# A change to a kernel

A Trainium2 kernel in raw Bass. Each change is traced through the code before it is run; then its result is given, and at the end why.

## The inputs

The reference program's inputs, by name, type and shape:

~~~text
x: float32 [32, 3, 224, 224]
txt: float32 [32, 77, 512]
L0_tok_w: float32 [512, 768]
L0_tok_b: float32 [512]
L0_attn_W_qkv: float32 [512, 1024]
L0_attn_W_proj: float32 [512, 512]
L0_attn_b_proj: float32 [512]
L0_ffn_gfc1_w: float32 [512, 512]
L0_ffn_gfc1_b: float32 [512]
L0_ffn_gfc2_w: float32 [8, 512]
L0_ffn_gfc2_b: float32 [8]
L0_ffn_W1: float32 [2048, 512]
L0_ffn_b1: float32 [2048]
L0_ffn_W2: float32 [512, 2048]
L0_ffn_b2: float32 [512]
L0_ffn_ln_g: float32 [512]
L0_ffn_ln_b: float32 [512]
L0_ffn_tv_W1: float32 [8, 2048, 512]
L0_ffn_tv_b1: float32 [8, 2048]
L0_ffn_tv_W2: float32 [8, 512, 2048]
L0_ffn_tv_b2: float32 [8, 512]
L0_ffn_tv_ln_g: float32 [8, 512]
L0_ffn_tv_ln_b: float32 [8, 512]
~~~

## The kernel

This version passes the check below. Parts that the changes do not touch are left out, as marked.

~~~python
from contextlib import ExitStack
import concourse.bass as bass
from concourse import mybir
F32 = mybir.dt.float32
F32R = mybir.dt.float32r
ALU = mybir.AluOpType
ACT = mybir.ActivationFunctionType
AX = mybir.AxisListType
P = 128
PATCH = 16
ALPHA = 100.0
ATTN_EPS = 1e-10
# ... lines 13 to 16 left out
class Chain:
    def __init__(self, eng, sem, turn=0, per_turn=0):
        self.eng, self.sem, self.turn, self.per_turn, self.n = eng, sem, turn, per_turn, 0
    def done(self, ins):
        ins.then_inc(self.sem, 1)
        self.n += 1
    def settle(self):
        self.eng.wait_ge(self.sem, self.turn * self.per_turn + self.n)
    def end(self):
        assert self.n == self.per_turn, (self.n, self.per_turn)
def stand(eng, idle):
    eng.sem_inc(idle, 1)
def early_fusion(nc, x, txt, tok_w, tok_b, w_qkv, w_proj, b_proj, gfc1_w, gfc1_b, gfc2_w, gfc2_b,
                 W1, b1, W2, b2, ln_g, ln_b, tv_W1, tv_b1, tv_W2, tv_b2, tv_ln_g, tv_ln_b, out):
    B, C, IMG, _ = x.shape
    HP = IMG // PATCH
    NPATCH = HP * HP
    S = NPATCH + txt.shape[1]
    SE = S + S % 2
    D = tok_w.shape[0]
    DC = D // P
    HEADS, HD = 8, 64
    E, F, _ = tv_W1.shape
    CI = C * PATCH
    HALF = HP // 2
    TILES = [(0, HALF * HP), (HALF * HP, HALF * HP), (NPATCH, S - NPATCH)]
    NT = len(TILES)
    CHUNKS = F // P
    GROUPS = B // GROUP
    TURNS = B // 2
    def scratch(name, shape, dtype=F32):
        return nc.dram_tensor(name, shape, dtype, kind="Internal").ap()
    h2_dram = scratch("h2_scratch", (B, S, D))
    x2_dram = scratch("x2_scratch", (B, P, 2, DC, SE))
    gh_dram = scratch("gh_scratch", (B, P, DC))
# ... lines 52 to 56 left out
    with ExitStack() as whole:
        in_use = []
        def sem(name):
            in_use.append(nc.alloc_semaphore(name))
            return in_use[-1]
# ... lines 62 to 65 left out
        def pair(name):
            return [sem(f"{name}{p}") for p in range(2)]
        ps = whole.enter_context(nc.psum_tensor("ps", [P, 8, 512], F32))
        ident = whole.enter_context(nc.sbuf_tensor("ident", [P, P], F32))
# ... lines 70 to 73 left out
def prepare_and_attend(env):
    (nc, sem, pair, end_phase, ps, ident, norm_gain, x, txt, tok_w, tok_b, w_qkv, w_proj, b_proj, gfc1_w, gfc1_b,
     W1, W2, ln_g, ln_b, tv_ln_g, tv_ln_b, h2_dram, x2_dram, gh_dram, w1_dram, w2_dram) = [env[k] for k in (
         "nc sem pair end_phase ps ident norm_gain x txt tok_w tok_b w_qkv w_proj b_proj gfc1_w gfc1_b "
         "W1 W2 ln_g ln_b tv_ln_g tv_ln_b h2_dram x2_dram gh_dram w1_dram w2_dram").split()]
    S, SE, D, DC, HEADS, HD, E, F, CI, HP, HALF, TILES, NT, TURNS, C, IMG = [env[k] for k in (
        "S SE D DC HEADS HD E F CI HP HALF TILES NT TURNS C IMG").split()]
    PAIRS_J = PATCH // 2
    HA = HD + 1
    with ExitStack() as scope:
        def sb(name, shape, dt=F32):
            return scope.enter_context(nc.sbuf_tensor(name, shape, dt))
        tok_wT = sb("tok_wT", [2 * CI, PAIRS_J, D])
        tok_bias = sb("tok_bias", [P, D])
        proj_bias = sb("proj_bias", [P, D])
        norm_bias = sb("norm_bias", [P, D])
        gate_bias = sb("gate_bias", [P, DC])
        ones = sb("ones", [P, P])
        wq = sb("wq", [P, 2, DC, D], F32R)
        wv = sb("wv", [P, 2, DC, D], F32R)
        wp = sb("wp", [P, 2, DC, D], F32R)
        wg = sb("wg", [P, 2, DC, D], F32R)
        with ExitStack() as inner:
            def sbi(name, shape, dt=F32):
                return inner.enter_context(nc.sbuf_tensor(name, shape, dt))
# ... lines 99 to 115 left out
            with nc.Block() as block:
# ... lines 117 to 159 left out
                def _(act):
# ... lines 161 to 163 left out
                    for n, (src, dst, k) in enumerate(pieces):
# ... lines 165 to 167 left out
                        nc.scalar.copy(base_high[:], raw_base[:]).then_inc(base_h, 1)
                        act.wait_ge(base_split, n + 1)
                        act.dma_start(flat(dst[0], k), base_high[:].bitcast(F32)).then_inc(base_out, 16)
                        act.dma_start(flat(dst[1], k), base_low[:].bitcast(F32)).then_inc(base_out, 16)
                @block.vector
                def _(dve):
# ... lines 174 to 179 left out
                    for ec in range(DC):
                        dve.tensor_copy(tok_perm[:, ec, :, :],
                                        raw_tok[:, ec, :].rearrange("p (ci j) -> p j ci", j=PATCH)).then_inc(perm_ready, 1)
                    for dc in range(DC):
                        dve.wait_ge(prep_pe, PAIRS_J + dc + 1)
                        split([wg[:, k, dc, :] for k in range(2)], ps[:, dc, :])
                    dve.wait_ge(ld_qkv, 16)
                    for dc in range(DC):
                        for kv, w in enumerate((wq, wv)):
                            cols = raw_qkv[:, dc, :].rearrange("p (d kv h) -> p kv h d", kv=2, h=HEADS)[:, kv]
# ... lines 190 to 193 left out
                    for own, loaded in ((norm_gain, ld_tvg), (norm_bias, ld_tvb)):
                        dve.wait_ge(loaded, 16)
                        for e in range(1, E):
                            mine.settle()
                            mine.done(dve.tensor_tensor(tv_norm[:, 0, :], tv_norm[:, 0, :], tv_norm[:, e, :], ALU.add))
                        mine.settle()
                        mine.done(dve.scalar_tensor_tensor(tv_norm[:, 0, :], own[:], -float(E), tv_norm[:, 0, :],
                                                           ALU.mult, ALU.add))
                        mine.settle()
                        dve.scalar_tensor_tensor(own[:], tv_norm[:, 0, :], LN_MERGE, own[:], ALU.mult,
                                                 ALU.add).then_inc(tv_used, 1)
                    for n in range(len(pieces)):
                        dve.wait_ge(base_h, n + 1)
                        dve.tensor_tensor(base_low[:], raw_base[:], base_high[:].bitcast(F32),
                                          ALU.subtract).then_inc(base_split, 1)
        end_phase()
        patches = [sb(f"patches{t}", [2 * CI, HALF, IMG]) for t in range(2)]
# ... lines 211 to 223 stand in the diff
        std = [sb(f"std{p}", [P, NT]) for p in range(2)]
        rstd = [sb(f"rstd{p}", [P, NT]) for p in range(2)]
        norm2 = [sb(f"norm2_{p}", [P, NT]) for p in range(2)]
        top = [sb(f"top{p}", [P, 1]) for p in range(2)]
        top_all = [sb(f"top_all{p}", [P, 1]) for p in range(2)]
        qsq = [sb(f"qsq{p}", [P, NT, HEADS]) for p in range(2)]
        root_a = [sb(f"root_a{p}", [P, HEADS]) for p in range(2)]
        root_b = [sb(f"root_b{p}", [P, 1]) for p in range(2)]
        inv = [sb(f"inv{p}", [P, HEADS]) for p in range(2)]
# ... lines 233 to 259 stand in the diff
                    for shift in range(2):
                        for c in range(C):
                            at = shift * CI + c * PATCH
                            sp.dma_start(patches[t][at:at + PATCH, :, 0:IMG - shift],
# ... lines 264 to 497 stand in the diff
                        mine.settle()
                        stand(dve, idle)
                        for t, (at, n) in enumerate(TILES):
# ... lines 501 to 552 stand in the diff
                        mine.done(dve.reciprocal(inv[p][:], inv[p][:]))
                        mine.settle()
                        mine.done(dve.tensor_scalar(exp_scale[p][:], inv[p][:], 2.0 * ALPHA, None, ALU.mult))
                        mine.done(dve.tensor_scalar(neg_scale[p][:], inv[p][:], -ALPHA, None, ALU.mult))
                        mine.settle()
# ... lines 558 to 605 stand in the diff
         "nc sem pair end_phase ps ident norm_gain gfc2_w gfc2_b b1 b2 tv_W1 tv_b1 tv_W2 tv_b2 out "
         "h2_dram x2_dram gh_dram w1_dram w2_dram gate_dram bias1_dram bias2_dram").split()]
    S, SE, D, DC, E, F, B, TILES, NT, CHUNKS, GROUPS = [env[k] for k in (
        "S SE D DC E F B TILES NT CHUNKS GROUPS").split()]
    MERGE_BANKS = 8
    QUARTERS = 4
    J1 = P // STRIPE // QUARTERS
    J2 = D // STRIPE // QUARTERS
    with ExitStack() as scope:
        def sb(name, shape, dt=F32):
            return scope.enter_context(nc.sbuf_tensor(name, shape, dt))
        pick1 = sb("pick1", [P, STRIPE, GROUP], F32R)
        pick2 = sb("pick2", [P, STRIPE, GROUP], F32R)
        with ExitStack() as inner:
            def sbi(name, shape, dt=F32):
                return inner.enter_context(nc.sbuf_tensor(name, shape, dt))
# ... lines 622 to 629 left out
            tokens = sbi("tokens", [1, B])
# ... lines 631 to 643 left out
            mix_ld, gh_ld, mix_dve, mix_pe, mix_out = sem("mix_ld"), sem("gh_ld"), sem("mix_dve"), sem("mix_pe"), sem("mix_out")
            reps_ready, gates_ready, mix_ready = sem("reps_ready"), sem("gates_ready"), sem("mix_ready")
            with nc.Block() as block:
                @block.sync
                def _(sp):
                    with nc.allow_non_contiguous_dma(reason="gate sums and biases, once"):
                        sp.dma_start(raw_gfc2[:], gfc2_w).then_inc(mix_ld, 16)
                        sp.dma_start(gate_row[:], gfc2_b.rearrange("(a e) -> a e", a=1)).then_inc(mix_ld, 16)
                        sp.dma_start(hidden[:], gh_dram.rearrange("b p m -> p b m")).then_inc(gh_ld, 16)
# ... lines 653 to 684 left out
                def _(dve):
# ... lines 686 to 690 left out
                    for m in range(DC):
                        cols = gfc2T[:, m, :]
# ... lines 693 to 731 left out
        gates = sb("gates", [P, 2, P])
# ... lines 733 to 1039 left out
~~~

## The check

Each version is built for the chip and then run in the instruction-level simulator with its race detector on. The run must end, and the outputs must be finite and agree with the reference within bounds. A version can fail by a data race, a semaphore race, a deadlock, NaN or inf, wrong values, a read of memory that it has not written, or a refusal by the build. The simulator fills memory that was never written with NaN and refuses most reads of bytes that still belong to an earlier tile.

## Change 1, to the kernel above

~~~diff
--- before.py
+++ after.py
@@ -211,13 +211,15 @@
         h = [sb(f"h{p}", [P, NT, D]) for p in range(2)]
         rows = [sb(f"rows{p}", [P, NT, D]) for p in range(2)]
         xT = [sb(f"xT{p}", [P, 2, DC, SE], F32R) for p in range(2)]
-        q = [sb(f"q{p}", [P, NT, HEADS, HA]) for p in range(2)]
-        v = [sb(f"v{p}", [P, NT, HEADS, HA]) for p in range(2)]
-        q_keys = sb("q_keys", [HA, HEADS, S])
-        q_queries = sb("q_queries", [HA, HEADS, SE])
+        v = [sb(f"v{p}", [P, NT, HEADS, P]) for p in range(2)]
+        q_keys = sb("q_keys", [P, HEADS, SE])
+        q_queries = sb("q_queries", [P, HEADS, SE])
+        pick_squares = sb("pick_squares", [P, 2])
         PROBS = 4
         probs = sb("probs", [P, PROBS, NT, SE])
-        squares = sb("squares", [P, D])
+        denoms = sb("denoms", [P, 2, SE])
+        inv_denoms = sb("inv_denoms", [P, 2, SE])
+        attn = sb("attn", [P, 2, SE])
         stats = [sb(f"stats{p}", [P, NT, 6]) for p in range(2)]
         moments = [sb(f"moments{p}", [P, NT, 2]) for p in range(2)]
         var_eps = [sb(f"var_eps{p}", [P, NT]) for p in range(2)]
@@ -233,27 +235,43 @@
         exp_scale = [sb(f"exp_scale{p}", [P, HEADS]) for p in range(2)]
         neg_scale = [sb(f"neg_scale{p}", [P, HEADS]) for p in range(2)]
         exp_bias = [sb(f"exp_bias{p}", [P, NT, HEADS]) for p in range(2)]
-        recip = sb("recip", [P, 2, 2, NT])
         gate_sum = [sb(f"gate_sum{p}", [P, DC]) for p in range(2)]
         patch_ld = pair("patch_ld")
         txt_ld, h_free, xT_free, h2_out, x2_out = pair("txt_ld"), pair("h_free"), pair("xT_free"), pair("h2_out"), pair("x2_out")
         init = sem("init")
-        tok_mm, x1T_mm, q_mm, v_mm, a_mm = pair("tok_mm"), pair("x1T_mm"), pair("q_mm"), pair("v_mm"), pair("a_mm")
-        qT_mm, score_mm, pv_mm, aT_mm, proj_mm = pair("qT_mm"), pair("score_mm"), pair("pv_mm"), pair("aT_mm"), pair("proj_mm")
+        tok_mm, x1T_mm, v_mm, qsq_mm, a_mm = pair("tok_mm"), pair("x1T_mm"), pair("v_mm"), pair("qsq_mm"), pair("a_mm")
+        qT_mm, score_mm, pv_mm, proj_mm = pair("qT_mm"), pair("score_mm"), pair("pv_mm"), pair("proj_mm")
         x2T_mm, gate_mm = pair("x2T_mm"), pair("gate_mm")
         var1, var2, std1, std2 = pair("var1"), pair("var2"), pair("std1"), pair("std2")
         x1_ready, x2_ready, top_ready, top_done = pair("x1_ready"), pair("x2_ready"), pair("top_ready"), pair("top_done")
         x1T_high, x1T_low, aT_high, aT_low = pair("x1T_high"), pair("x1T_low"), pair("aT_high"), pair("aT_low")
         x2T_high, x2T_low = pair("x2T_high"), pair("x2T_low")
-        q_copied, v_copied, q_ready, roots = pair("q_copied"), pair("v_copied"), pair("q_ready"), pair("roots")
+        v_copied, qsq_ready, roots = pair("v_copied"), pair("qsq_ready"), pair("roots")
         scales, keys_ready, queries_ready, exp_done = pair("scales"), pair("keys_ready"), pair("queries_ready"), pair("exp_done")
-        attn_ready, biased, h2_ready, h2_biased, gate_done = (pair("attn_ready"), pair("biased"), pair("h2_ready"),
-                                                             pair("h2_biased"), pair("gate_done"))
-        att_dve, stats_done, idle = sem("att_dve"), sem("stats_done"), sem("idle")
+        denoms_ready, divided, biased, h2_ready, h2_biased, gate_done = (
+            pair("denoms_ready"), pair("divided"), pair("biased"), pair("h2_ready"), pair("h2_biased"), pair("gate_done"))
+        first_dve, unit_dve = sem("first_dve"), pair("unit_dve")
+        stats_done, idle = sem("stats_done"), sem("idle")
         x_view = x.rearrange("b c (hp i) w -> b c i hp w", i=PATCH)
-        def bank(p, k):
-            return ps[:, 4 * p + k, :]
+        TOK_BANKS = [7, 6]
+        X1T_BANKS = [0, 1, 6]
+        QT_BANKS = [4, 5, 0, 1]
+        V_BANKS = [6, 4, 5]
+        QSQ_BANK, A_BANK = 1, 0
+        PV_BANKS = [2, 3, 4, 5]
+        PROJ_BANKS = X2T_BANKS = [7, 2, 3]
+        HP2 = HEADS // 2
+        def half(hd):
+            return slice(0, HD) if hd % 2 == 0 else slice(HD, P)
+        def other(hd):
+            return half(hd + 1)
         with nc.Block() as block:
+            def units(eng, unit):
+                with eng.Fori(0, TURNS - 1) as i:
+                    unit(i, 0, i, True, True)
+                    unit(i, 1, i + 1, True, True)
+                unit(TURNS - 1, 0, TURNS - 1, True, False)
+                unit(TURNS - 1, 1, TURNS, False, False)
             @block.sync
             def _(sp):
                 def load_patches(b, t):
@@ -264,234 +282,269 @@
                                          x_view[b, c][:, HALF * t:HALF * (t + 1), shift:IMG]).then_inc(patch_ld[t], 16)
                 def load_txt(b, p):
                     sp.dma_start(h[p][0:TILES[2][1], 2, :], txt[b]).then_inc(txt_ld[p], 16)
+                def unit(i, p, j, has_next, has_second):
+                    if has_second:
+                        for t in range(2):
+                            sp.wait_ge(tok_mm[1 - p], 2 * j + t + 1)
+                            stand(sp, idle)
+                            load_patches(2 * i + 2 + p, t)
+                    sp.wait_ge(h2_biased[p], NT * i + NT)
+                    for t, (at, n) in enumerate(TILES):
+                        sp.dma_start(h2_dram[2 * i + p, at:at + n, :], h[p][0:n, t, :]).then_inc(h2_out[p], 16)
+                    sp.wait_ge(h2_out[p], 16 * NT * i + 16 * NT)
+                    sp.sem_inc(h_free[p], 1)
+                    if has_second:
+                        load_txt(2 * i + 2 + p, p)
+                    sp.wait_ge(x2T_low[p], NT * i + NT)
+                    sp.wait_ge(gate_done[p], DC * i + 2 * DC)
+                    stand(sp, idle)
+                    sp.dma_start(x2_dram[2 * i + p], xT[p][:].bitcast(F32)).then_inc(x2_out[p], 16)
+                    sp.dma_start(gh_dram[2 * i + p], gate_sum[p][:]).then_inc(x2_out[p], 16)
+                    sp.wait_ge(x2_out[p], 32 * i + 32)
+                    sp.sem_inc(xT_free[p], 1)
                 for p in range(2):
                     sp.sem_inc(h_free[p], 1)
                     sp.sem_inc(xT_free[p], 1)
                     load_txt(p, p)
                 for t in range(2):
                     load_patches(0, t)
-                def turn(i, last=False):
-                    for t in range(2):
-                        sp.wait_ge(tok_mm[0], 2 * i + t + 1)
-                        load_patches(2 * i + 1, t)
-                    if not last:
-                        for t in range(2):
-                            sp.wait_ge(tok_mm[1], 2 * i + t + 1)
-                            load_patches(2 * i + 2, t)
-                    for p in range(2):
-                        sp.wait_ge(h2_biased[p], NT * i + NT)
-                        for t, (at, n) in enumerate(TILES):
-                            sp.dma_start(h2_dram[2 * i + p, at:at + n, :], h[p][0:n, t, :]).then_inc(h2_out[p], 16)
-                        sp.wait_ge(x2T_low[p], NT * i + NT)
-                        sp.wait_ge(gate_done[p], DC * i + 2 * DC)
-                        sp.dma_start(x2_dram[2 * i + p], xT[p][:].bitcast(F32)).then_inc(x2_out[p], 16)
-                        sp.dma_start(gh_dram[2 * i + p], gate_sum[p][:]).then_inc(x2_out[p], 16)
-                        sp.wait_ge(h2_out[p], 16 * NT * i + 16 * NT)
-                        sp.sem_inc(h_free[p], 1)
-                        if not last:
-                            load_txt(2 * i + 2 + p, p)
-                        sp.wait_ge(x2_out[p], 32 * i + 32)
-                        sp.sem_inc(xT_free[p], 1)
-                with sp.Fori(0, TURNS - 1) as i:
-                    turn(i)
-                turn(TURNS - 1, last=True)
+                for t in range(2):
+                    sp.wait_ge(tok_mm[0], t + 1)
+                    load_patches(1, t)
+                units(sp, unit)
             @block.gpsimd
             def _(pool):
+                def begin(i, p):
+                    pool.wait_ge(top_ready[p], i + 1)
+                    stand(pool, idle)
+                    nc.gpsimd.partition_all_reduce(top_all[p][:], top[p][:], P,
+                                                   bass.bass_isa.ReduceOp.max).then_inc(top_done[p], 1)
+                    pool.wait_ge(x1_ready[p], NT * i + NT)
+                    for t, (at, n) in enumerate(TILES):
+                        nc.gpsimd.tensor_tensor(h[p][0:n, t, :], h[p][0:n, t, :], proj_bias[0:n, :],
+                                                ALU.add).then_inc(biased[p], 1)
+                def unit(i, p, j, has_next, has_second):
+                    pool.wait_ge(x2_ready[p], NT * i + NT)
+                    for t, (at, n) in enumerate(TILES):
+                        nc.gpsimd.tensor_tensor(h[p][0:n, t, :], h[p][0:n, t, :], norm_bias[0:n, :],
+                                                ALU.add).then_inc(h2_biased[p], 1)
+                    if has_second:
+                        begin(i + 1, p)
                 for p in range(2):
                     nc.gpsimd.memset(v[p][:], 1.0).then_inc(init, 1)
-                with pool.Fori(0, TURNS) as i:
-                    for p in range(2):
-                        pool.wait_ge(top_ready[p], i + 1)
-                        stand(pool, idle)
-                        nc.gpsimd.partition_all_reduce(top_all[p][:], top[p][:], P,
-                                                       bass.bass_isa.ReduceOp.max).then_inc(top_done[p], 1)
-                        pool.wait_ge(x1_ready[p], NT * i + NT)
-                        for t, (at, n) in enumerate(TILES):
-                            nc.gpsimd.tensor_tensor(h[p][0:n, t, :], h[p][0:n, t, :], proj_bias[0:n, :],
-                                                    ALU.add).then_inc(biased[p], 1)
-                    for p in range(2):
-                        pool.wait_ge(x2_ready[p], NT * i + NT)
-                        for t, (at, n) in enumerate(TILES):
-                            nc.gpsimd.tensor_tensor(h[p][0:n, t, :], h[p][0:n, t, :], norm_bias[0:n, :],
-                                                    ALU.add).then_inc(h2_biased[p], 1)
+                begin(0, 0)
+                begin(0, 1)
+                units(pool, unit)
             @block.tensor
             def _(pe):
-                def three_passes(dst, w, w_at, xT_p, cols, tokens_out):
-                    n = 0
-                    for wk, xk in ((0, 0), (1, 0), (0, 1)):
+                PARTS = ((0, 0), (1, 0), (0, 1))
+                def rows_out(dst, w, p, cols):
+                    for n, (wk, xk) in enumerate(PARTS):
                         for dc in range(DC):
-                            moving, still = w[:, wk, dc, w_at], xT_p[:, xk, dc, cols]
-                            if not tokens_out:
-                                moving, still = still, moving
-                            m = pe.matmul(dst, still, moving, start=(n == 0), stop=(n == 3 * DC - 1))
-                            n += 1
+                            m = pe.matmul(dst, xT[p][:, xk, dc, cols], w[:, wk, dc, :],
+                                          start=(n + dc == 0), stop=(n == 2 and dc == DC - 1))
                     return m
-                def turn_rows(i, p, ready, signal):
+                def columns_out(dst, w, p, chunk):
+                    for n, (wk, xk) in enumerate(PARTS):
+                        for dc in range(DC):
+                            m = pe.matmul(dst, w[:, wk, dc, chunk * P:(chunk + 1) * P], xT[p][:, xk, dc, :],
+                                          start=(n + dc == 0), stop=(n == 2 and dc == DC - 1))
+                    return m
+                def turn_rows(i, p, ready, signal, banks):
                     for t, (at, n) in enumerate(TILES):
-                        pe.wait_ge(ready[p], ready_per(ready) * i + (t + 1 if ready is not attn_ready else 2 * HEADS // 2))
+                        pe.wait_ge(ready[p], NT * i + t + 1)
                         for dc in range(DC):
-                            m = pe.transpose(bank(p, t)[:, dc * n:(dc + 1) * n], rows[p][0:n, t, dc * P:(dc + 1) * P],
+                            m = pe.transpose(ps[:, banks[t], dc * n:(dc + 1) * n], rows[p][0:n, t, dc * P:(dc + 1) * P],
                                              ident[0:n, 0:n])
                         m.then_inc(signal[p], 1)
-                def ready_per(ready):
-                    return HEADS if ready is attn_ready else NT
-                def tokens(i, p):
-                    pe.wait_ge(gate_done[p], DC * i + DC)
+                def tokens(i, p, before=None, between=None):
                     for t in range(2):
+                        if t and between is not None:
+                            sums_of_squares(*between)
+                        if before is not None:
+                            if t == 0:
+                                pe.wait_ge(x2T_low[p], NT * before[0] + 1)
+                            else:
+                                pe.wait_ge(v_copied[1 - p], NT * before[1] + 1)
                         pe.wait_ge(patch_ld[t], 2 * C * 16 * (2 * i + p + 1))
+                        if t and before is None and p:
+                            pe.wait_ge(v_copied[0], 1)
                         for jj in range(PAIRS_J):
-                            m = pe.matmul(bank(p, t)[0:TILES[t][1], :], patches[t][:, :, 2 * jj:IMG:PATCH],
+                            m = pe.matmul(ps[0:TILES[t][1], TOK_BANKS[t], :], patches[t][:, :, 2 * jj:IMG:PATCH],
                                           tok_wT[:, jj, :], start=(jj == 0), stop=(jj == PAIRS_J - 1))
                         m.then_inc(tok_mm[p], 1)
-                def queries_values(i, p):
+                def queries(i, p):
                     pe.wait_ge(x1T_low[p], NT * i + NT)
-                    for t, (at, n) in enumerate(TILES):
-                        three_passes(bank(p, t)[0:n, :], wq, slice(None), xT[p], slice(at, at + n), True)\
-                            .then_inc(q_mm[p], 1)
+                    for k in range(HP2):
+                        columns_out(ps[:, QT_BANKS[k], 0:SE], wq, p, k).then_inc(qT_mm[p], 1)
+                def values(i, p):
                     for t, (at, n) in enumerate(TILES):
                         if t:
-                            pe.wait_ge(q_copied[p], NT * i + t)
-                        three_passes(bank(p, (3 + t) % 4)[0:n, :], wv, slice(None), xT[p], slice(at, at + n), True)\
-                            .then_inc(v_mm[p], 1)
-                QT_BANKS = [0, 1, 3, 2]
-                def turn_queries(i, p):
-                    pe.wait_ge(q_ready[p], NT * i + NT)
+                            pe.wait_ge(queries_ready[p], 4 * HP2 * i + 4 * t)
+                        rows_out(ps[0:n, V_BANKS[t], :], wv, p, slice(at, at + n)).then_inc(v_mm[p], 1)
+                def squares(i, p):
+                    pe.wait_ge(queries_ready[p], 4 * HP2 * i + 4 * HP2)
                     for t, (at, n) in enumerate(TILES):
-                        m = pe.matmul(bank(p, 2)[:, 0:HEADS], ones[0:n, :], qsq[p][0:n, t, :], start=(t == 0), stop=(t == NT - 1))
+                        for hd in range(HEADS):
+                            m = pe.matmul(ps[0:n, QSQ_BANK, t * HEADS + hd:t * HEADS + hd + 1], q_queries[:, hd, at:at + n],
+                                          pick_squares[:, hd % 2:hd % 2 + 1], start=True, stop=True)
+                    m.then_inc(qsq_mm[p], 1)
+                def sums_of_squares(i, p):
+                    pe.wait_ge(qsq_ready[p], NT * i + NT)
+                    for t, (at, n) in enumerate(TILES):
+                        m = pe.matmul(ps[:, A_BANK, 0:HEADS], ones[0:n, :], qsq[p][0:n, t, :], start=(t == 0), stop=(t == NT - 1))
                     m.then_inc(a_mm[p], 1)
+                def attend(i, p):
+                    pe.wait_ge(keys_ready[p], HEADS * i + HEADS)
+                    pe.wait_ge(gate_done[1 - p], DC * i + DC * (1 + p))
                     pe.wait_ge(v_copied[p], NT * i + NT)
-                    for hd in range(HEADS):
-                        if hd == 3:
-                            pe.wait_ge(roots[p], 2 * i + 2)
-                        if hd >= 4:
-                            pe.wait_ge(queries_ready[p], HEADS * i + hd - 3)
-                        for t, (at, n) in enumerate(TILES):
-                            m = pe.transpose(bank(p, QT_BANKS[hd % 4])[0:HA, at:at + n], q[p][0:n, t, hd, :], ident[0:n, 0:n])
-                        m.then_inc(qT_mm[p], 1)
-                def attend(i, p):
-                    pe.wait_ge(queries_ready[p], HEADS * i + HEADS)
-                    pe.wait_ge(keys_ready[p], HEADS * i + HEADS)
                     def scores(hd):
                         for s, (at, n) in enumerate(TILES):
                             k = NT * hd + s
                             if k >= 2:
                                 pe.wait_ge(exp_done[p], NT * HEADS * i + k - 1)
-                            pe.matmul(bank(p, k % 2)[0:n, 0:SE], q_keys[:, hd, at:at + n], q_queries[:, hd, :],
+                            pe.matmul(ps[0:n, k % 2, 0:SE], q_keys[:, hd, at:at + n], q_queries[:, hd, :],
                                       start=True, stop=True).then_inc(score_mm[p], 1)
-                    def values(hd):
+                    def weighted(hd):
                         pe.wait_ge(exp_done[p], NT * HEADS * i + NT * hd + NT)
-                        if hd % 2 == 0 and hd >= 4:
-                            pe.wait_ge(attn_ready[p], HEADS * i + hd - 2)
-                        o = bank(p, 2 + hd // 2 % 2)[:, 0:2 * NT * HA].rearrange("p (k t d) -> p k t d", k=2, t=NT)
-                        for t, (at, n) in enumerate(TILES):
-                            for s, (sat, sn) in enumerate(TILES):
-                                m = pe.matmul(o[0:n, hd % 2, t, :], probs[0:sn, hd % PROBS, s, at:at + n],
-                                              v[p][0:sn, s, hd, :], start=(s == 0), stop=(s == NT - 1))
-                        if hd % 2:
-                            m.then_inc(pv_mm[p], 1)
-                    for hd in range(HEADS + 1):
-                        if hd < HEADS:
-                            scores(hd)
-                        if hd:
-                            values(hd - 1)
+                        if hd >= 4:
+                            pe.wait_ge(divided[p], HEADS * i + hd - 3)
+                        for s, (at, n) in enumerate(TILES):
+                            m = pe.matmul(ps[:, PV_BANKS[hd % 4], 0:SE], v[p][0:n, s, hd, :], probs[0:n, hd % PROBS, s, :],
+                                          start=(s == 0), stop=(s == NT - 1))
+                        m.then_inc(pv_mm[p], 1)
+                    scores(0)
+                    for hd in range(HEADS):
+                        if hd + 1 < HEADS:
+                            scores(hd + 1)
+                        weighted(hd)
                 def project(i, p):
-                    pe.wait_ge(aT_low[p], NT * i + NT)
+                    pe.wait_ge(aT_low[p], HP2 * i + HP2)
                     for t, (at, n) in enumerate(TILES):
-                        three_passes(bank(p, t)[0:n, :], wp, slice(None), xT[p], slice(at, at + n), True)\
-                            .then_inc(proj_mm[p], 1)
-                def gates(i, p):
+                        rows_out(ps[0:n, PROJ_BANKS[t], :], wp, p, slice(at, at + n)).then_inc(proj_mm[p], 1)
+                def gates(i, p, j=None):
                     pe.wait_ge(x2T_low[p], NT * i + NT)
+                    if j is not None:
+                        pe.wait_ge(roots[1 - p], 2 * j + 2)
                     for m in range(DC):
-                        three_passes(bank(p, m)[:, 0:SE], wg, slice(m * P, (m + 1) * P), xT[p], slice(0, SE), False)\
-                            .then_inc(gate_mm[p], 1)
+                        columns_out(ps[:, m, 0:SE], wg, p, m).then_inc(gate_mm[p], 1)
+                def unit(i, p, j, has_next, has_second):
+                    o = 1 - p
+                    attend(i, p)
+                    if has_next:
+                        turn_rows(j, o, x1_ready, x1T_mm, X1T_BANKS)
+                    project(i, p)
+                    if has_next:
+                        queries(j, o)
+                    turn_rows(i, p, x2_ready, x2T_mm, X2T_BANKS)
+                    if has_next:
+                        values(j, o)
+                        squares(j, o)
+                    if has_second:
+                        tokens(i + 1, p, before=(i, j), between=(j, o))
+                    elif has_next:
+                        sums_of_squares(j, o)
+                    gates(i, p, j if has_next else None)
                 pe.wait_ge(init, 4)
-                with pe.Fori(0, TURNS) as i:
-                    for p in range(2):
-                        tokens(i, p)
-                    for p in range(2):
-                        turn_rows(i, p, x1_ready, x1T_mm)
-                        queries_values(i, p)
-                    for p in range(2):
-                        turn_queries(i, p)
-                        attend(i, p)
-                    for p in range(2):
-                        turn_rows(i, p, attn_ready, aT_mm)
-                        project(i, p)
-                    for p in range(2):
-                        turn_rows(i, p, x2_ready, x2T_mm)
-                        gates(i, p)
+                tokens(0, 0)
+                turn_rows(0, 0, x1_ready, x1T_mm, X1T_BANKS)
+                queries(0, 0)
+                values(0, 0)
+                squares(0, 0)
+                tokens(0, 1, between=(0, 0))
+                units(pe, unit)
             @block.scalar
             def _(act):
                 def root_of_variance(i, p, var, std_sem):
                     act.wait_ge(var[p], i + 1)
                     nc.scalar.activation(std[p][:], var_eps[p][:], ACT.Sqrt).then_inc(std_sem[p], 1)
-                def high_part(i, p, mm, signal):
+                def high_part(i, p, mm, signal, banks):
                     for t, (at, n) in enumerate(TILES):
                         act.wait_ge(mm[p], NT * i + t + 1)
                         nc.scalar.copy(xT[p][:, 0, :, at:at + n],
-                                       bank(p, t)[:, 0:DC * n].rearrange("p (c n) -> p c n", c=DC)).then_inc(signal[p], 1)
-                def copy_q(i, p):
-                    for t, (at, n) in enumerate(TILES):
-                        act.wait_ge(q_mm[p], NT * i + t + 1)
-                        nc.scalar.copy(q[p][0:n, t, :, 0:HD],
-                                       bank(p, t)[0:n, :].rearrange("p (h d) -> p h d", h=HEADS)).then_inc(q_copied[p], 1)
-                def queries(i, p):
+                                       ps[:, banks[t], 0:DC * n].rearrange("p (c n) -> p c n", c=DC)).then_inc(signal[p], 1)
+                def turned_queries(i, p, pairs):
+                    for k in pairs:
+                        act.wait_ge(qT_mm[p], HP2 * i + k + 1)
+                        for hd in (2 * k, 2 * k + 1):
+                            src = ps[half(hd), QT_BANKS[k], 0:SE]
+                            nc.scalar.copy(q_queries[half(hd), hd, :], src).then_inc(queries_ready[p], 1)
+                            nc.scalar.activation(q_queries[other(hd), hd, :], src, ACT.Square).then_inc(queries_ready[p], 1)
+                def softmax_roots(i, p):
                     act.wait_ge(a_mm[p], i + 1)
-                    nc.scalar.activation(root_a[p][:], bank(p, 2)[:, 0:HEADS], ACT.Sqrt).then_inc(roots[p], 1)
+                    nc.scalar.activation(root_a[p][:], ps[:, A_BANK, 0:HEADS], ACT.Sqrt).then_inc(roots[p], 1)
                     act.wait_ge(top_done[p], i + 1)
                     nc.scalar.activation(root_b[p][:], top_all[p][:], ACT.Sqrt, scale=float(D)).then_inc(roots[p], 1)
-                    for hd in range(HEADS):
-                        act.wait_ge(qT_mm[p], HEADS * i + hd + 1)
-                        nc.scalar.copy(q_queries[:, hd, 0:S], bank(p, [0, 1, 3, 2][hd % 4])[0:HA, 0:S])\
-                            .then_inc(queries_ready[p], 1)
-                def exponentials(i, p):
+                def attend(i, p):
                     act.wait_ge(scales[p], NT * i + NT)
+                    def copy_denominators(k):
+                        for hd in (2 * k, 2 * k + 1):
+                            act.wait_ge(pv_mm[p], HEADS * i + hd + 1)
+                            nc.scalar.copy(denoms[half(hd), k % 2, :], ps[other(hd), PV_BANKS[hd % 4], 0:SE])\
+                                .then_inc(denoms_ready[p], 1)
+                    def high_of_pair(k):
+                        act.wait_ge(divided[p], HEADS * i + 2 * k + 2)
+                        nc.scalar.copy(xT[p][:, 0, k, 0:S], attn[:, k % 2, 0:S]).then_inc(aT_high[p], 1)
                     for hd in range(HEADS):
                         if hd >= PROBS:
-                            act.wait_ge(pv_mm[p], HEADS // 2 * i + (hd - PROBS) // 2 + 1)
+                            act.wait_ge(pv_mm[p], HEADS * i + hd - PROBS + 1)
                         for s, (at, n) in enumerate(TILES):
                             k = NT * hd + s
                             act.wait_ge(score_mm[p], NT * HEADS * i + k + 1)
-                            nc.scalar.activation(probs[0:n, hd % PROBS, s, 0:S], bank(p, k % 2)[0:n, 0:S], ACT.Exp,
+                            nc.scalar.activation(probs[0:n, hd % PROBS, s, :], ps[0:n, k % 2, 0:SE], ACT.Exp,
                                                  bias=exp_bias[p][0:n, s, hd:hd + 1],
                                                  scale=exp_scale[p][0:n, hd:hd + 1]).then_inc(exp_done[p], 1)
+                        if hd >= 3 and hd % 2 == 1:
+                            copy_denominators((hd - 3) // 2)
+                        if hd >= 4 and hd % 2 == 0:
+                            high_of_pair((hd - 4) // 2)
+                    high_of_pair(HP2 - 2)
+                    copy_denominators(HP2 - 1)
+                    high_of_pair(HP2 - 1)
                 def gate_sums(i, p):
                     for m in range(DC):
                         act.wait_ge(gate_mm[p], DC * i + m + 1)
-                        nc.scalar.activation(bank(p, m)[:, 0:S], bank(p, m)[:, 0:S], ACT.Relu, bias=gate_bias[:, m:m + 1],
+                        nc.scalar.activation(ps[:, m, 0:S], ps[:, m, 0:S], ACT.Relu, bias=gate_bias[:, m:m + 1],
                                              accum_out=gate_sum[p][:, m:m + 1]).then_inc(gate_done[p], 1)
+                def unit(i, p, j, has_next, has_second):
+                    o = 1 - p
+                    attend(i, p)
+                    if has_next:
+                        act.wait_ge(xT_free[o], j + 1)
+                        high_part(j, o, x1T_mm, x1T_high, X1T_BANKS)
+                        turned_queries(j, o, range(0, 2))
+                    root_of_variance(i, p, var2, std2)
+                    if has_next:
+                        turned_queries(j, o, range(2, HP2))
+                    high_part(i, p, x2T_mm, x2T_high, X2T_BANKS)
+                    if has_next:
+                        softmax_roots(j, o)
+                    if has_second:
+                        root_of_variance(i + 1, p, var1, std1)
+                    gate_sums(i, p)
                 for p in range(2):
                     act.sem_inc(gate_done[p], DC)
-                with act.Fori(0, TURNS) as i:
-                    for p in range(2):
-                        root_of_variance(i, p, var1, std1)
-                    for p in range(2):
-                        act.wait_ge(xT_free[p], i + 1)
-                        high_part(i, p, x1T_mm, x1T_high)
-                        copy_q(i, p)
-                    for p in range(2):
-                        queries(i, p)
-                        exponentials(i, p)
-                    for p in range(2):
-                        high_part(i, p, aT_mm, aT_high)
-                    for p in range(2):
-                        root_of_variance(i, p, var2, std2)
-                    for p in range(2):
-                        high_part(i, p, x2T_mm, x2T_high)
-                        gate_sums(i, p)
+                root_of_variance(0, 0, var1, std1)
+                act.wait_ge(xT_free[0], 1)
+                high_part(0, 0, x1T_mm, x1T_high, X1T_BANKS)
+                turned_queries(0, 0, range(HP2))
+                softmax_roots(0, 0)
+                root_of_variance(0, 1, var1, std1)
+                units(act, unit)
             @block.vector
             def _(dve):
                 for p in range(2):
                     dve.memset(moments[p][:], 0.0).then_inc(stats_done, 1)
                     dve.memset(qsq[p][:], 0.0).then_inc(stats_done, 1)
                     dve.memset(xT[p][:, :, :, S:SE].bitcast(F32), 0.0).then_inc(stats_done, 1)
-                dve.memset(q_queries[:, :, S:SE], 0.0).then_inc(stats_done, 1)
-                dve.memset(q_keys[HD:HA, :, :], 1.0).then_inc(init, 1)
-                dve.wait_ge(stats_done, 7)
+                dve.memset(pick_squares[0:HD, 0:1], 0.0).then_inc(stats_done, 1)
+                dve.memset(pick_squares[0:HD, 1:2], 1.0).then_inc(stats_done, 1)
+                dve.memset(pick_squares[HD:P, 0:1], 1.0).then_inc(stats_done, 1)
+                dve.memset(pick_squares[HD:P, 1:2], 0.0).then_inc(stats_done, 1)
+                dve.memset(q_keys[:], -0.5).then_inc(init, 1)
+                dve.wait_ge(stats_done, 10)
                 dve.engine_nop().then_inc(init, 1)
-                PER_TURN = 78
-                with dve.Fori(0, TURNS) as i:
-                    mine = Chain(dve, att_dve, i, PER_TURN)
+                def own(mine):
                     def statistics(p, var):
                         for t, (at, n) in enumerate(TILES):
                             mine.done(dve.bn_stats(stats[p][0:n, t, :], h[p][0:n, t, :]))
@@ -501,52 +554,52 @@
                             mine.done(dve.bn_aggr(moments[p][0:n, t, :], stats[p][0:n, t, :]))
                         mine.settle()
                         dve.tensor_scalar(var_eps[p][:], moments[p][:, :, 1], LN_EPS, None, ALU.add).then_inc(var[p], 1)
-                    def normalise(p, std_sem, ready):
+                    def normalise(i, p, std_sem, ready):
                         dve.wait_ge(std_sem[p], i + 1)
                         mine.done(dve.reciprocal(rstd[p][:], std[p][:]))
                         mine.settle()
                         for t, (at, n) in enumerate(TILES):
                             dve.tensor_scalar(rows[p][0:n, t, :], h[p][0:n, t, :], moments[p][0:n, t, 0:1],
                                               rstd[p][0:n, t:t + 1], ALU.subtract, ALU.mult).then_inc(ready[p], 1)
-                    def token_statistics(p):
+                    def token_statistics(i, p):
                         dve.wait_ge(h_free[p], i + 1)
                         for t in range(2):
                             n = TILES[t][1]
                             dve.wait_ge(tok_mm[p], 2 * i + t + 1)
-                            mine.done(dve.tensor_tensor(h[p][0:n, t, :], bank(p, t)[0:n, :], tok_bias[0:n, :], ALU.add))
+                            mine.done(dve.tensor_tensor(h[p][0:n, t, :], ps[0:n, TOK_BANKS[t], :], tok_bias[0:n, :], ALU.add))
                         dve.wait_ge(txt_ld[p], 16 * i + 16)
                         mine.settle()
                         statistics(p, var1)
-                    def first_norm(p):
-                        normalise(p, std1, x1_ready)
+                    def first_norm(i, p):
+                        normalise(i, p, std1, x1_ready)
                         mine.done(dve.tensor_tensor(norm2[p][:], rstd[p][:], rstd[p][:], ALU.mult))
                         mine.settle()
                         mine.done(dve.tensor_tensor(norm2[p][:], norm2[p][:], moments[p][:, :, 1], ALU.mult))
                         mine.settle()
                         dve.tensor_reduce(top[p][:], norm2[p][:], AX.X, ALU.max).then_inc(top_ready[p], 1)
-                    def low_part(p, high, low):
+                    def low_part(i, p, high, low, banks):
                         for t, (at, n) in enumerate(TILES):
                             dve.wait_ge(high[p], NT * i + t + 1)
                             dve.tensor_tensor(xT[p][:, 1, :, at:at + n],
-                                              bank(p, t)[:, 0:DC * n].rearrange("p (c n) -> p c n", c=DC),
+                                              ps[:, banks[t], 0:DC * n].rearrange("p (c n) -> p c n", c=DC),
                                               xT[p][:, 0, :, at:at + n].bitcast(F32), ALU.subtract).then_inc(low[p], 1)
-                    def copy_v_square_q(p):
-                        for t, (at, n) in enumerate(TILES):
-                            dve.wait_ge(q_copied[p], NT * i + t + 1)
-                            qt = q[p][0:n, t, :, 0:HD]
-                            sq = squares[0:n, :].rearrange("p (h d) -> p h d", h=HEADS)
-                            mine.done(dve.tensor_tensor(sq, qt, qt, ALU.mult))
-                            mine.settle()
-                            mine.done(dve.tensor_reduce(qsq[p][0:n, t, :], sq, AX.X, ALU.add))
-                            mine.settle()
-                            dve.tensor_scalar(q[p][0:n, t, :, HD], qsq[p][0:n, t, :], -0.5, None,
-                                              ALU.mult).then_inc(q_ready[p], 1)
+                    def keys(i, p, pairs):
+                        for hd in range(2 * pairs[0], 2 * pairs[-1] + 2):
+                            dve.wait_ge(queries_ready[p], 2 * HEADS * i + 2 * hd + 1)
+                            dve.tensor_copy(q_keys[half(hd), hd, :], q_queries[half(hd), hd, :]).then_inc(keys_ready[p], 1)
+                    def copy_values(i, p):
                         for t, (at, n) in enumerate(TILES):
                             dve.wait_ge(v_mm[p], NT * i + t + 1)
-                            dve.tensor_copy(v[p][0:n, t, :, 0:HD],
-                                            bank(p, (3 + t) % 4)[0:n, :].rearrange("p (h d) -> p h d", h=HEADS))\
-                                .then_inc(v_copied[p], 1)
-                    def softmax_scales(p):
+                            src = ps[0:n, V_BANKS[t], :].rearrange("p (k e d) -> p k e d", e=2, d=HD)
+                            dst = v[p][0:n, t, :, :].rearrange("p (k e) (f d) -> p k e f d", e=2, f=2)
+                            mine.done(dve.tensor_copy(dst[:, :, 0, 0, :], src[:, :, 0, :]))
+                            dve.tensor_copy(dst[:, :, 1, 1, :], src[:, :, 1, :]).then_inc(v_copied[p], 1)
+                    def copy_squares(i, p):
+                        dve.wait_ge(qsq_mm[p], i + 1)
+                        for t, (at, n) in enumerate(TILES):
+                            dve.tensor_copy(qsq[p][0:n, t, :], ps[0:n, QSQ_BANK, t * HEADS:(t + 1) * HEADS])\
+                                .then_inc(qsq_ready[p], 1)
+                    def softmax_scales(i, p):
                         dve.wait_ge(roots[p], 2 * i + 2)
                         mine.done(dve.tensor_scalar(inv[p][:], root_a[p][:], root_b[p][:, 0:1], ATTN_EPS, ALU.mult, ALU.add))
                         mine.settle()
@@ -558,48 +611,67 @@
                         for t in range(NT):
                             dve.tensor_tensor(exp_bias[p][:, t, :], qsq[p][:, t, :], neg_scale[p][:],
                                               ALU.mult).then_inc(scales[p], 1)
-                    def keys(p):
-                        for hd in range(HEADS):
-                            dve.wait_ge(queries_ready[p], HEADS * i + hd + 1)
-                            dve.tensor_copy(q_keys[0:HD, hd, :], q_queries[0:HD, hd, 0:S])\
-                                .then_inc(keys_ready[p], 1)
-                    def divide(p):
-                        for k in range(HEADS // 2):
-                            dve.wait_ge(pv_mm[p], HEADS // 2 * i + k + 1)
-                            o = bank(p, 2 + k % 2)[:, 0:2 * NT * HA].rearrange("p (k t d) -> p k t d", k=2, t=NT)
-                            for n, t0, t1 in ((TILES[0][1], 0, 2), (TILES[2][1], 2, 3)):
-                                mine.done(dve.reciprocal(recip[0:n, k % 2, :, t0:t1], o[0:n, :, t0:t1, HD]))
+                    def divide(i, p):
+                        def low_of_pair(k):
+                            dve.wait_ge(aT_high[p], HP2 * i + k + 1)
+                            dve.tensor_tensor(xT[p][:, 1, k, 0:S], attn[:, k % 2, 0:S], xT[p][:, 0, k, 0:S].bitcast(F32),
+                                              ALU.subtract).then_inc(aT_low[p], 1)
+                        for k in range(HP2):
+                            dve.wait_ge(denoms_ready[p], HEADS * i + 2 * k + 2)
+                            mine.done(dve.reciprocal(inv_denoms[:, k % 2, :], denoms[:, k % 2, :]))
                             mine.settle()
-                            for n, t0, t1 in ((TILES[0][1], 0, 2), (TILES[2][1], 2, 3)):
-                                a = rows[p][0:n, t0:t1, 2 * k * HD:(2 * k + 2) * HD].rearrange("p t (k d) -> p k t d", k=2)
-                                r = recip[0:n, k % 2, :, t0:t1].unsqueeze(3).to_broadcast([n, 2, t1 - t0, HD])
-                                dve.tensor_tensor(a, o[0:n, :, t0:t1, 0:HD], r, ALU.mult).then_inc(attn_ready[p], 1)
-                    def residual(p):
+                            for hd in (2 * k, 2 * k + 1):
+                                dve.tensor_tensor(attn[half(hd), k % 2, :], ps[half(hd), PV_BANKS[hd % 4], 0:SE],
+                                                  inv_denoms[half(hd), k % 2, :], ALU.mult).then_inc(divided[p], 1)
+                            if k:
+                                low_of_pair(k - 1)
+                        low_of_pair(HP2 - 1)
+                    def residual(i, p):
                         dve.wait_ge(biased[p], NT * i + NT)
                         for t, (at, n) in enumerate(TILES):
                             dve.wait_ge(proj_mm[p], NT * i + t + 1)
-                            mine.done(dve.tensor_tensor(h[p][0:n, t, :], bank(p, t)[0:n, :], h[p][0:n, t, :], ALU.add))
+                            mine.done(dve.tensor_tensor(h[p][0:n, t, :], ps[0:n, PROJ_BANKS[t], :], h[p][0:n, t, :], ALU.add))
                         mine.settle()
                         statistics(p, var2)
-                    for p in range(2):
-                        token_statistics(p)
-                    for p in range(2):
-                        first_norm(p)
-                    for p in range(2):
-                        low_part(p, x1T_high, x1T_low)
-                        copy_v_square_q(p)
-                    for p in range(2):
-                        keys_of = keys(p)
-                        softmax_scales(p)
-                        divide(p)
-                    for p in range(2):
-                        low_part(p, aT_high, aT_low)
-                        residual(p)
-                    for p in range(2):
-                        normalise(p, std2, x2_ready)
-                    for p in range(2):
-                        low_part(p, x2T_high, x2T_low)
-                    mine.end()
+                    return (token_statistics, first_norm, low_part, keys, copy_values, copy_squares, softmax_scales,
+                            divide, residual, normalise)
+                first = Chain(dve, first_dve, 0, 0)
+                (token_statistics, first_norm, low_part, keys, copy_values, copy_squares, softmax_scales, divide,
+                 residual, normalise) = own(first)
+                token_statistics(0, 0)
+                first_norm(0, 0)
+                low_part(0, 0, x1T_high, x1T_low, X1T_BANKS)
+                keys(0, 0, range(HP2))
+                copy_values(0, 0)
+                copy_squares(0, 0)
+                softmax_scales(0, 0)
+                token_statistics(0, 1)
+                first_norm(0, 1)
+                def unit(i, p, j, has_next, has_second):
+                    o = 1 - p
+                    mine = Chain(dve, unit_dve[p], i, DVE_PER_UNIT)
+                    (token_statistics, first_norm, low_part, keys, copy_values, copy_squares, softmax_scales, divide,
+                     residual, normalise) = own(mine)
+                    divide(i, p)
+                    if has_next:
+                        low_part(j, o, x1T_high, x1T_low, X1T_BANKS)
+                    residual(i, p)
+                    if has_next:
+                        keys(j, o, range(0, 2))
+                    normalise(i, p, std2, x2_ready)
+                    if has_next:
+                        keys(j, o, range(2, HP2))
+                    low_part(i, p, x2T_high, x2T_low, X2T_BANKS)
+                    if has_next:
+                        copy_values(j, o)
+                        copy_squares(j, o)
+                        softmax_scales(j, o)
+                    if has_second:
+                        token_statistics(i + 1, p)
+                        first_norm(i + 1, p)
+                        mine.end()
+                units(dve, unit)
+DVE_PER_UNIT = 32
 def mix_and_feed_forward(env):
     (nc, sem, pair, end_phase, ps, ident, norm_gain, gfc2_w, gfc2_b, b1, b2, tv_W1, tv_b1, tv_W2, tv_b2, out,
      h2_dram, x2_dram, gh_dram, w1_dram, w2_dram, gate_dram, bias1_dram, bias2_dram) = [env[k] for k in (
~~~

### Trace

1. The diff, in order.
- Buffers: `q`, `squares`, `recip` go; `v` becomes `[P, NT, HEADS, P]`; `q_keys`, `q_queries` become 128 partitions tall; `pick_squares`, `denoms`, `inv_denoms`, `attn` are new.
- Semaphores: `qsq_mm`, `qsq_ready`, `denoms_ready`, `divided`, `first_dve`, `unit_dve` come in; several pairs go.
- Banks: `bank(p, k)` becomes TOK 7,6; X1T 0,1,6; QT 4,5,0,1; V 6,4,5; QSQ 1; A 0; PV 2–5; PROJ/X2T 7,2,3; scores 0,1; gates 0–3.
- `units` staggers the two parities. SP, Pool, PE, ACT and DVE streams are rewritten with a prologue.
- `DVE_PER_UNIT = 32`.

2. Does 32 match? `divide` does 4, `residual` 3 plus `statistics` 6, `normalise` 1, `copy_values` 3, `softmax_scales` 4, `token_statistics` 2+6, `first_norm` 1+2. The sum is 4+9+1+3+4+8+3 = 32. The old count of 39 per parity, 78 in all, fits the same 6. `mine.end()` runs only with `has_second`, where all terms are present. Closed.

3. Mathematics and layout. Even head: values in columns 0:64 of `v`, ones in 64:128; odd head swapped, by `dst[:, :, 0, 0, :]` and `dst[:, :, 1, 1, :]`. So `ps[half(hd)]` holds sums and `ps[other(hd)]` holds denominators, as the ACT copy and DVE multiply read them. `q_keys` is -0.5 in the other half and `q_queries` holds squares there, giving q·k − |q|²/2. `pick_squares` column 0 is one on 64:128, where even heads keep their squares. Closed.

4. First writers. `v` and `q_keys` memsets precede PE through `pe.wait_ge(init, 4)`: two Pool memsets, `q_keys`, and the nop after `stats_done` 10 (6 + 4). The pad column of `q_queries` comes from the zeroed pad of `xT`. Both halves of `denoms` are written before `denoms_ready` 2k+2. Closed.

5. Operands. Partition starts are 0 or 64; the multiply in `divide` has one PSUM input and matching start quadrants. DVE and ACT write fp32-sized words. No refusal appears. The SBUF total rests on S, and no sum is formed here.

6. Attention loop, heads 0, 4, 7. `weighted(4)` reuses bank 2 after `divided >= 1`, which follows head 0's multiply and, through `denoms_ready`, its denominator copy. ACT `exp(4)` waits `pv_mm >= 1` for the probs slot. `copy_denominators(1)` at hd 5 needs `pv_mm` 4; `weighted(3)` precedes `scores(5)` on PE, so no cycle. `copy_denominators(2)` at hd 7 needs 6; `weighted(5)` precedes `scores(7)`. `attn` slot 0 is rewritten at k=2 after `low_of_pair(0)`, which waited `aT_high` 1. Closed.

7. Shared `q_queries`/`q_keys`. ACT rewrites them for (j,o) after `qT_mm[o]`, issued after all of `attend(i,p)`; the Trainium skill states that matmuls complete in program order. Closed.

8. Steady-state banks in unit (i,p). X1T 0,1 follow `weighted(7)`, which waited 24 exponentials. QT 4,5 follow `aT_low`. V 4,5 follow `queries_ready` 4 and 8. `tokens` bank 7 waits `x2T_low`. Gates bank 0 must follow ACT's read of the A bank: `gates` has `pe.wait_ge(roots[1 - p], 2 * j + 2)`. Bank 1 follows through `qsq_ready`, waited before A is written. The next `attend` waits that unit's `gate_done`. So in steady state the A read precedes the next scores.

9. Bank 6 in `tokens`: `v_copied` rides on the second of two DVE copies. Is the first copy's read covered? The skill calls the VectorE queue strict FIFO, and says the next op does not start until the pipe empties, but the two copies have no wait between them. This stays a lesser doubt.

10. The prologue, where no `gates` precedes the first attention. PE runs `tokens(0,0)`, turn, `queries`, `values`, `squares`, then `tokens(0, 1, between=(0, 0))`, then `attend(0, 0)`. Inside `between`, `sums_of_squares(0,0)` writes `ps[:, A_BANK, 0:HEADS]`, bank 0, and raises `a_mm[0]` to 1. ACT then reads it: `nc.scalar.activation(root_a[p][:], ps[:, A_BANK, 0:HEADS], ACT.Sqrt).then_inc(roots[p], 1)`. Which PE wait follows that read?

11. PE waits from there to `scores(0)`:
- `v_copied[0] >= 1`, from DVE `copy_values`, before `copy_squares`.
- `patch_ld[1]`, from SP loads that depend on `tok_mm[0]`, an earlier PE event.
- `keys_ready[0] >= 8`: DVE `keys(0,0)`, which follows `queries_ready`, before `a_mm` exists.
- `gate_done[1] >= DC * 0 + DC * 1`: already met by the opening `act.sem_inc(gate_done[p], DC)`, ahead of every activation.
- `v_copied[0] >= 3`: DVE before `qsq_ready`.
- Inside `scores(0)`, k = 0 has no `exp_done` wait, because `if k >= 2`.

None is raised after the square root. The `roots[0]` wait that exists for this parity's first turn is DVE's in `softmax_scales(0,0)`, whose `scales` only ACT's `attend` awaits.

12. So `pe.matmul(ps[0:n, k % 2, 0:SE], q_keys...)` with k = 0 writes bank 0, columns 0:SE, partitions 0:n, overlapping columns 0:8 that ACT reads. The only thing between is eight matmuls of token tile 1, which is time and no ordering. The skill says two engines in one bank and quadrant at once collide, and asks for a semaphore guard by bank.

13. Could ACT be ordered earlier by another chain? The first later PE wait depending on ACT's softmax stage is `exp_done` for k = 2, after the k = 0 write is issued. No chain exists.

14. Remaining places. (0,1) and later turns are guarded by step 8; the last unit with `has_next` still passes j to `gates`. SP: `h_free` reaches i+2 for `token_statistics(i+1,p)`, and `xT_free` is awaited at j+1. Pool's `begin(0,1)` needs only prologue work. No deadlock or mismatched count was found.

15. Forecast: the certain missing edge is the first turn's A-bank read by ScalarE against the first score matmul, both in bank 0. It exists on every schedule whether or not the two happen to overlap, and the race detector should report it. Bank 6 in step 9 ranks below. The version should fail by a data race.

Verdict before the run: it fails with a data race (chance of passing: 6 in 100).

### Result

The version failed with a data race.

~~~text
PsumBankConflict: PSUM bank conflict (core 0): PE WRITE(ps) and the earlier Activation READ(ps) both use PSUM bank 0, partitions 0-31, and nothing orders them: the earlier instruction is Activation instruction #53 and engine PE is only synchronized with Activation instructions through #52.
Prior Instruction I-2223 : ACT Activation wait:S[a_mm0]>=1 out=[dt.float32@root_a0_set:[[8, 128], [1, 8]]] in=[dt.float32@ps_set:[[4096, 128], [1, 8]], 0, 1, 0] func=ActivationFunctionType.Sqrt  update:S[roots0]++1
Current Instruction I-908 :  PE Matmult wait:S[v_copied0]>=R[PE_tmp_905] out=[dt.float32@ps_set:[[4096, 98], [1, 274]]] in=[dt.float32@q_queries_set:[[2192, 128], [1, 274]], dt.float32@q_keys_set:[[2192, 128], [1, 98]]] start_tensor_calc=True stop_tensor_calc=True tile_size=(128, 128) tile_position=(0, 0)  update:S[score_mm0]++1
~~~

## Trying a fix

Steps 10 to 12 found it: Activation #53, waiting `a_mm0`, reads bank 0; PE holds Activation only through #52 when the `score_mm0` matmul writes there. A repair is a PE wait on `roots[0]` before the first `attend`; later turns have it in `gates`.

~~~diff
--- before.py
+++ after.py
@@ -453,4 +453,5 @@
                 squares(0, 0)
                 tokens(0, 1, between=(0, 0))
+                pe.wait_ge(roots[0], 2)
                 units(pe, unit)
             @block.scalar
~~~

The count 2 covers both first-turn square roots, so the bank 0 read ends before the first score matmul. ACT needs only `a_mm[0]`, already issued, and Pool's `top_done[0]`, so no cycle arises, and the next increments of `roots[0]` follow later PE work. The other bank handovers recount as ordered. The remaining risk is a second fault hidden behind the first, in left-out lines or in the numbers. Chance of passing: 85 in 100.

The patched version passed the check.

The run confirms that the wait closes the reported pair; the patched version was not run on a chip. It cures the fault. Count 1 already covers the bank 0 read; count 2 also waits for `root_b`, which reads no PSUM. What is given up is the overlap of the first two score matmuls with both roots. `pe.wait_ge(roots[p], 2 * i + 2)` in `attend` would serve too, repeated every turn.

## Why change 1 failed

The deciding rule is on the PSUM page of the Trainium skill: guard PSUM by bank and quadrant with semaphores. Before the change, `pe.wait_ge(roots[p], 2 * i + 2)` at `hd == 3` stood ahead of the transposes into `bank(p, 2)`, which then held the sums of squares. A chip that overlaps the two accesses would raise a collision and may return wrong data; even without overlap in one cycle, a late read would find scores.

The trace in hindsight. The forecast before the first run was right, and steps 10 to 13 decided it. Step 7 is false in one detail: ACT rewrites only `q_queries`, while `q_keys` is rewritten by DVE's `keys`, after `queries_ready`; that write still follows `attend(i,p)`, so the step's conclusion stands.

Step 5 left the space sum open; the failing version reached the simulator, so it was built. Step 9's bank 6 handover is unchanged in the patched version, where `v_copied` still rides on the second copy. The checker accepted it; on a chip it is not run.

To carry over. When a loop is staggered and its first turn moves into a prologue, list for each PSUM bank that passes from a reader on one engine to a writer on another the wait, or the chain of waits, that orders the read before the write, separately for the prologue's handover into the loop. A guard in a stage that first runs after the write in question, as in `gates` here, does not protect that handover; a guard in `attend`, ahead of the write, would.
